# A change to a kernel

A Trainium2 kernel in raw Bass. Each change is traced through the code before it is run; then its result is given, and at the end why.

## The inputs

From the reference program:

~~~python
kernel_name = 'mk_adj_ffn_d1_adj_r2_8df035'
_drawn_inputs = setup_inputs
def setup_inputs(seed: int=0):
    np.random.seed(seed)
    _w = jnp.asarray
    def _rec_inputs():
        import jax
        import jax.numpy as jnp
        _gk = jax.random.key(seed)
        x = 4.136e-05 + 0.9999 * jax.random.normal(jax.random.fold_in(_gk, 1), (4096, 256), jnp.float32)
        _a = jax.random.bernoulli(jax.random.fold_in(_gk, 2), 0.000488281, (4096, 4096))
        _a = jnp.logical_or(_a, jnp.swapaxes(_a, -1, -2))
        _a = jnp.logical_or(_a, jnp.eye(4096, dtype=bool))
        _af = _a.astype(jnp.float32)
        adj = _af
        return (x, adj)
    x, adj = _rec_inputs()
    def _L0_gnn_setup():
        import jax, jax.numpy as jnp
        import numpy as np
        N = 8192
        D_IN = 256
        D_OUT = 256
        AVG_DEG = 32.0
        key = jax.random.key(seed)
        k1, k2, k3, k4 = jax.random.split(key, 4)
        p = AVG_DEG / N
        adjacency = (jax.random.uniform(k1, (N, N)) < p).astype(jnp.float32)
        adjacency = jnp.maximum(adjacency, adjacency.T)
        node_degree = jnp.sum(adjacency, axis=1, keepdims=True) + 1.0
        x = jax.random.normal(k2, (N, D_IN), dtype=jnp.float32)
        W = jax.random.normal(k3, (D_IN, D_OUT), dtype=jnp.float32) * (1.0 / np.sqrt(D_IN))
        b = jax.random.normal(k4, (D_OUT,), dtype=jnp.float32) * 0.01
        return {'x': x, 'adjacency': adjacency, 'node_degree': node_degree, 'W': W, 'b': b}
    _L0_gnn_all = _L0_gnn_setup()
    _L0_gnn_in = {k: v for k, v in _L0_gnn_all.items() if k in ('W', 'b')}
    del _L0_gnn_all
    def _L0_ffn_setup():
        import jax, jax.numpy as jnp
        import numpy as np
        IN_DIM = 256
        HID = 512
        E = 16
        TOPK = 2
        key = jax.random.key(seed)
        ks = jax.random.split(key, 8)
        s = 0.02
        x = jax.random.normal(ks[0], (4, 1024, IN_DIM), dtype=jnp.float32)
        Wr = jax.random.normal(ks[1], (IN_DIM, E), dtype=jnp.float32) * s
        br = jnp.zeros((E,), dtype=jnp.float32)
        W1 = jax.random.normal(ks[2], (E, IN_DIM, HID), dtype=jnp.float32) * s
        b1 = jnp.zeros((E, HID), dtype=jnp.float32)
        W2 = jax.random.normal(ks[3], (E, HID, IN_DIM), dtype=jnp.float32) * s
        b2 = jnp.zeros((E, IN_DIM), dtype=jnp.float32)
        return {'x': x, 'Wr': Wr, 'br': br, 'W1': W1, 'b1': b1, 'W2': W2, 'b2': b2}
    _L0_ffn_all = _L0_ffn_setup()
    _L0_ffn_in = {k: v for k, v in _L0_ffn_all.items() if k in ('Wr', 'br', 'W1', 'b1', 'W2', 'b2')}
    del _L0_ffn_all
    return {'x': x, 'adj': adj, 'L0_gnn_W': _L0_gnn_in['W'], 'L0_gnn_b': _L0_gnn_in['b'], 'L0_ffn_Wr': _L0_ffn_in['Wr'], 'L0_ffn_br': _L0_ffn_in['br'], 'L0_ffn_W1': _L0_ffn_in['W1'], 'L0_ffn_b1': _L0_ffn_in['b1'], 'L0_ffn_W2': _L0_ffn_in['W2'], 'L0_ffn_b2': _L0_ffn_in['b2']}
def setup_inputs(seed=0):
    import zlib
    import numpy as np
    out = dict(_drawn_inputs(seed))
    spreads = {'L0_ffn_br': (0.0, 0.287), 'L0_ffn_b1': (0.0, 0.8), 'L0_ffn_b2': (0.0, 0.272)}
    factors = {'L0_gnn_b': 8.0}
    for name, (base, spread) in spreads.items():
        noise = np.random.default_rng([zlib.crc32(name.encode()), seed]).standard_normal(out[name].shape)
        drawn = base * np.exp(spread * noise) if base else spread * noise
        out[name] = jnp.asarray(drawn.astype(out[name].dtype))
    for name, factor in factors.items():
        out[name] = (out[name] * factor).astype(out[name].dtype)
    return out
~~~

## The kernel

This version passes the check below. Parts that the changes do not touch are left out, as marked.

~~~python
from contextlib import ExitStack
import numpy as np
import concourse.bass as bass
from concourse import mybir
ALU = mybir.AluOpType
ACT = mybir.ActivationFunctionType
AX_X = mybir.AxisListType.X
F32 = mybir.dt.float32
F16 = mybir.dt.float16
I32 = mybir.dt.int32
U32 = mybir.dt.uint32
P = 128
N = 4096
D = 256
E = 16
H = 512
TOPK = 2
T = N // P
DC = D // P
HC = H // P
CH = 4
CW = N // CH
JC = CW // P
# ... lines 24 to 30 stand in the diff
TURN = 2
Q = 4
PQ = P // Q
RUN = 4
WE = 2 * (DC * H + HC * D)
EARLY = E // 2
G = 2 * CH
GRAPH = 4
XC = CH
XT = T // XC
HW = D + 2
EPS = 1e-5
CAP = N
# ... lines 44 to 47 left out
ROOM = CAP + P
PLACES = E * ROOM + P
RW = 272
SX = 2.0 ** 11
SY = 2.0 ** 9
SW = 2.0 ** 8
SH = 2.0 ** 6
def build(nc, x, adj, gnn_W, gnn_b, Wr, br, W1, b1, W2, b2, out):
    ctx = ExitStack()
    def sb(name, shape, dt):
        return ctx.enter_context(nc.sbuf_tensor(name, shape, dt))
    def sem(name):
        return ctx.enter_context(nc.semaphore(name))
# ... lines 61 to 68 stand in the diff
        return e * WE + (2 * which + part) * DC * H
    abuf = sb("abuf", [P, AB * Q * CW], F16)
    arrived = abuf[:, :].rearrange("p (k a w) -> p k a w", k=AB, a=Q)
    b1all = abuf[:, :].bitcast(F32)
    hgs = sb("hgs", [P, 2, H], F32)
    at_xg = sb("at_xg", [P, 2 * U * RW], F16)
    at = at_xg[:, 0:CH * CW].rearrange("p (c w) -> p c w", c=CH)
    wst = sb("wst", [P, 2, DC * H], F32)
    hg = [hgs[:, k, :] for k in range(2)]
    feat = sb("feat", [P, 2, TOPK, RW], F32)
    xgT = feat[:, :, 0, 0:D].bitcast(F16)
    xseT = sb("xseT", [P, 2, D], F32)
    qs = xseT[:, 0, :]
    hh = xseT[:, :, :].bitcast(F16)
    hl = sb("hl", [P, 2, DC * D], F16)
    xg = [at_xg[:, k * 2 * RW:(k + 1) * 2 * RW].bitcast(F32) for k in range(U)]
    xg16 = [g[:, 0:D].bitcast(F16) for g in xg]
# ... lines 86 to 89 left out
    wg_arrival = orows[:, 4:6, :]
    gb = orows[:, 2, :]
    gbm = sb("gbm", [P, D], F16)
    gb_ones = sb("gb_ones", [P, P], F16)
    wr = sb("wr", [P, DC, E], F32)
    brb = sb("brb", [P, E], F32)
    b2s = orows[0:E, 6, :]
    b2l = orows[0:E, 3, :].bitcast(F16)[:, 0:D]
    b2hl = sb("b2hl", [P, D], F16)
    sel = sb("sel", [P, E], F16)
    id32 = sb("id32", [P, P], F32)
    id16 = sb("id16", [P, P], F16)
    before = sb("before", [P, P], F16)
    rest = sb("rest", [P, P], F16)
    ones16 = sb("ones16", [P, P], F16)
    iota_e = sb("iota_e", [P, E], F32)
    iota_p = sb("iota_p", [P, 1], F32)
    first_block = sb("first_block", [P, E], F32)
# ... lines 108 to 120 stand in the diff
    parts = [feat[:, k, :, 0:D].bitcast(F16).rearrange("p k (v d) -> p v k d", v=2) for k in range(2)]
    rowinfo = feat[:, :, :, D:D + 2]
    pad_at = sb("pad_at", [1, E], I32)
    warm = sb("warm", [P, 1], F32)
    base = [orows[:, 7 - k, :] for k in range(2)]
    deg = sb("deg", [P, 2], F32)
    bst = sb("bst", [P, 6], F32)
    mv = sb("mv", [P, 2], F32)
    vr = sb("vr", [P, 2], F32)
    bs = sb("bs", [P, 2], F32)
    lg = sb("lg", [P, E], F32)
    ex2 = sb("ex2", [P, 1], F32)
    p8 = sb("p8", [P, 8], F32)
    i8 = sb("i8", [P, 8], U32)
    sc = sb("sc", [P, 8], F32)
    i2 = sb("i2", [P, 2], F32)
    oh = sb("oh", [P, 2, 2, E], F32)
    msk = sb("msk", [P, 2, E], F16)
    run = sb("run", [P, E], F32)
    firsts = sb("firsts", [P, E], F16)
    junk = sb("junk", [P, 2, E], F32)
    posf = sb("posf", [P, 2], F32)
    posi = sb("posi", [P, 2, 2], I32)
    ids = sb("ids", [P, T], I32)
    cnt = sb("cnt", [P, E], F32)
    nblk = sb("nblk", [P, E], F32)
    cum = sb("cum", [P, E], F32)
    tbl = sb("tbl", [P, 8], F32)
# ... lines 149 to 155 stand in the diff
    ps_X = banks[1]
# ... lines 157 to 163 stand in the diff
    q_o = banks[6:8]
    S = {}
    def ev(name):
        if name not in S:
            S[name] = sem(name)
        return S[name]
    def after(eng, name, t):
        eng.wait_ge(ev(name), t + 1)
    def passed(eng):
        eng.sem_inc(ev("passed"), 1)
    CONSTANTS = 14
    base_out = [sem(f"base_out{k}") for k in range(2)]
    x_in = [sem(f"x_in{c}") for c in range(XC)]
# ... lines 177 to 188 left out
    x_v = x.rearrange("(b n q h) d -> b q n (h d)", b=Q, q=PQ, h=2)
    adj_v = adj.rearrange("(a n i h) (b c) -> n h b i a c", a=Q, i=PQ, h=2, b=Q)
    out_v = out.rearrange("(a n i h) d -> n h a i d", a=Q, i=PQ, h=2)
    def load_adj(eng, i, k, b):
        eng.dma_start(arrived[b * PQ:(b + 1) * PQ, k % AB, :, :],
                      adj_v[bass.ds(pair(i, k), 1), k % 2, b, :, :, :].rearrange("n i a c -> i (n a) c"))\
           .then_inc(a_in[k % AB], 16)
    def load_x(eng, c, b):
        eng.dma_start(xin[b * PQ:(b + 1) * PQ, c * XT:(c + 1) * XT, :].rearrange("p (n h) d -> p n (h d)", h=2),
                      x_v[b][:, c * XT // 2:(c + 1) * XT // 2, :]).then_inc(x_in[c], 16)
# ... lines 199 to 231 left out
    def staged(slot, which):
        return wst[:, slot, :].rearrange("p (c n) -> p c n", c=(DC, HC)[which])
# ... lines 234 to 240 left out
        return isinstance(q, int) and q == 0
    def is_block(at, q, r):
        return isinstance(at[0], int) and at == (q, r)
    def in_table(q, r):
        return blk(q, r) - U
    def write_pads(eng, which):
        eng.wait_ge(ev("counted_out"), 1)
        for e in range(*PADS[which]):
            at_place = eng.value_load(pad_at[0:1, e:e + 1], min_val=e * ROOM, max_val=e * ROOM + CAP)
            eng.dma_start(rows[bass.ds(at_place, P), :], pad[:, :]).then_inc(padded[which], 16)
    def after_pads(eng, which):
        first, end = PADS[which]
        eng.wait_ge(padded[which], 16 * (end - first))
# ... lines 254 to 262 stand in the diff
            sp.dma_start(dst, src).then_inc(ev("consts_in"), 16)
        for c in (2, 3):
            for b in QUEUE[0] + QUEUE[1]:
                load_x(sp, c, b)
        def store_base(i, k):
            after(sp, "base_made", tile(i, k))
            sp.dma_start(out_v[bass.ds(pair(i, k), 1), k % 2, :, :, :].rearrange("n a i d -> (n a) i d"), base[k % 2])\
              .then_inc(base_out[k % 2], 16)
        def load_b1():
            sp.wait_ge(ev("at_made"), T * CH)
            b1_v = b1.rearrange("(c e) h -> c (e h)", c=CH).unsqueeze(1)
            n = E * H // CH
            for c in range(CH):
                sp.dma_start(b1all[:, c * n:(c + 1) * n], b1_v[c].broadcast_to([P, n])).then_inc(ev("b1_in"), 16)
        def step(i, k):
# ... lines 278 to 282 left out
            if isinstance(t, int) and t == 0:
                sp.wait_ge(ev("b2_cut"), 1)
                after(sp, "b2_zeros", 0)
                sp.dma_start(b2hl[E:2 * E, :], b2l).then_inc(ev("b2_in"), 16)
            if k % 2 == 0 and is_(t, lambda t: t < T):
                which = k // 2
                if is_(i, lambda i: i >= 1):
                    sp.wait_ge(ev("w_cut"), i * 2 + which - 1)
                sp.dma_start(staged(which, which), w_dram(i, which)).then_inc(w_in[which], 16)
        over_tiles(sp, step)
        def load_block(q, r):
            if not isinstance(q, int) or q > 0:
                after_added(sp, q - 1, r)
            if fixed(q):
                row = r * ROOM
            else:
                passed(sp)
                row = sp.value_load(tab[0:1, bass.ds(in_table(q, r), 1)], min_val=0, max_val=PLACES - P)
            sp.dma_start(xg[r], rows[bass.ds(row, P), :]).then_inc(xg_in[r], 16)
        def load_late(j):
            sp.wait_ge(ev("w_cut"), 2 * EARLY + (j - 1 if j >= 2 else 0))
            sp.dma_start(staged(j % 2, j % 2), w_dram(EARLY + j // 2, j % 2)).then_inc(w_late[j % 2], 16)
        AHEAD = 4
        def bstep(q, r):
# ... lines 307 to 309 left out
            if is_block(nxt, 0, PADS[1][0]):
                after_pads(sp, 1)
            if is_block(nxt, 1, 0):
                after(sp, "table_made", 0)
                sp.wait_ge(ev("spare_pads"), 16)
                after_pads(sp, 2)
# ... lines 316 to 319 left out
        write_pads(sp, 0)
        for odd in (0, 1):
            sp.wait_ge(listed[odd], 16 * TOPK * T // 2)
        sp.wait_ge(ev("multiplied"), T * CH)
        after_pads(sp, 0)
        for r in range(AHEAD):
            load_block(0, r)
        over_blocks(sp, bstep)
        for b in (BLOCKS - 2, BLOCKS - 1):
            after_added(sp, *divmod(b, U))
    @block.tensor
    def _(pe):
# ... lines 332 to 338 left out
        def xf_T(s, odd):
# ... lines 340 to 342 left out
            for c in range(DC):
                mm = pe.transpose(ps_X[:, c * P:(c + 1) * P], xf[:, odd, c * P:(c + 1) * P], id32[:, :])
            mm.then_inc(ev("xf_T"), 1)
        def logits(r):
# ... lines 347 to 349 left out
            for c in range(DC):
                mm = pe.matmul(ps_S[:, 0:E], xfT[:, c * P:(c + 1) * P], wr[:, c, :], start=c == 0, stop=c == DC - 1)
            mm.then_inc(ev("logits"), 1)
        def rank(v, odd):
            after(pe, "mask_made", v)
            pe.matmul(ps_P[:, 0:E], before[:, :], msk[:, odd, :], start=False, stop=True, skip_group_check=True)\
              .then_inc(ev("ranked"), 1)
        def count(v, odd):
            after(pe, "place_read", v)
            pe.matmul(ps_P[:, 0:E], rest[:, :], msk[:, odd, :], start=False, stop=True, skip_group_check=True)\
              .then_inc(ev("counted"), 1)
        def own_parts(t):
            return [part.rearrange("p n d -> p (n d)")
                    for part in (yh[:, bass.ds(t, 1), 0:D], yl[:, bass.ds(t, 1), :])]
        def own_rows(t, odd):
            for part in own_parts(t):
                pe.matmul(ps_acc[odd][:, 0:D], id16[:, :], part, start=False, stop=False)
        def neighbours(odd, j):
            c = j // JC
            w = at[:, c, :].rearrange("p (n i h) -> p n h i", n=JC // 2, h=2)[:, j % JC // 2, j % 2, :]
            both = [lambda: pe.matmul(ps_acc[odd][:, 0:D + 1], w, yh[:, j, 0:D + 1],
                                      start=j == 0, stop=j == T - 1),
                    lambda: pe.matmul(ps_acc[odd][:, 0:D], w, yl[:, j, :], start=False, stop=False)]
            if j == T - 1:
                both.reverse()
            for product in both:
# ... lines 376 to 403 stand in the diff
                    after(pe, "y_low", j)
                    neighbours(0, j)
                    if j == JC:
                        own_rows(0, 0)
                        after(pe, "gb_cut", 0)
                        after(pe, "gb_ones", 0)
                        own_product(0)
        def step(i, k):
            t, odd = tile(i, k), k % 2
            s, r = t - 1, t - 2
            has_t = is_(t, lambda t: 1 <= t < T)
            has_s = is_(s, lambda s: 0 <= s < T)
            has_r = is_(r, lambda r: 0 <= r < T)
            for g in range(G):
# ... lines 418 to 421 left out
                        after(pe, "pooled", t - 2)
                if has_t:
                    for j in range(g * JC // 2, (g + 1) * JC // 2):
                        neighbours(odd, j)
                if g == 0 and has_t:
                    own_rows(t, odd)
                    own_product(t)
                if g == 4 and has_r:
                    rank(r, odd)
                if g == 5 and has_s:
                    xf_T(s, 1 - odd)
                if g == 6 and has_r:
# ... lines 434 to 442 stand in the diff
            landed(pe, xg_in, q, r)
            for c in range(2 * DC):
                mm = pe.transpose(q_x[r % 2][:, c * P:(c + 1) * P], xg16[r][:, c * P:(c + 1) * P], id16[:, :])
            mm.then_inc(ev("tokens_T"), 1)
        expert = {}
        def expert_of(q, r):
            if fixed(q):
                return r
            return pe.value_load(tab[0:1, bass.ds(in_table(q, r) + P, 1)], min_val=0, max_val=E - 1)
        def hidden(q, r):
            e = expert[r] = expert_of(q, r)
            pe.wait_ge(ev("w_cut"), e * 2 + 2)
            after(pe, "tokens_T_copied", blk(q, r))
            n = 0
            for c in range(DC):
                high = xgT[:, r % 2, c * P:(c + 1) * P]
                low = xgT[:, r % 2, D + c * P:D + (c + 1) * P]
                wh = wall[:, bass.ds(w_at(e, 0, 0) + c * H, H)]
                wl = wall[:, bass.ds(w_at(e, 0, 1) + c * H, H)]
                for a, w in ((high, wh), (high, wl), (low, wh)):
                    mm = pe.matmul(q_h[r % 2][:, :], a, w, start=n == 0, stop=n == 3 * DC - 1)
                    n += 1
            mm.then_inc(ev("hidden"), 1)
        def hidden_T(q, r):
            after(pe, "gelued", blk(q, r))
            for c in range(HC):
                mm = pe.transpose(q_g[r % 2][:, c * P:(c + 1) * P], hg[r % 2][:, c * P:(c + 1) * P], id32[:, :])
            mm.then_inc(ev("hidden_T"), 1)
        def expert_out(q, r):
# ... lines 472 to 477 left out
            for c in range(HC):
                high, low = hh[:, r % 2, c * P:(c + 1) * P], hl[:, r % 2, c * P:(c + 1) * P]
                wh = wall[:, bass.ds(w_at(e, 1, 0) + c * D, D)]
                wl = wall[:, bass.ds(w_at(e, 1, 1) + c * D, D)]
                for a, w in ((high, wh), (high, wl), (low, wh)):
                    mm = pe.matmul(q_o[r % 2][:, 0:D], a, w, start=False, stop=n == 3 * HC - 1)
                    n += 1
            mm.then_inc(ev("expert_out"), 1)
        pe.wait_ge(ev("table_step"), 14)
        for k, c in enumerate((3, 4)):
            mm = pe.matmul(ps_R[0:1, k * P:(k + 1) * P], tbl[:, c:c + 1], id32[:, :], start=True, stop=True)
        mm.then_inc(ev("table_T"), 1)
        after(pe, "earlier_ready", 0)
        pe.matmul(ps_S[0:1, 0:P], tbl[:, 5:6], id32[:, :], start=True, stop=True).then_inc(ev("earlier_T"), 1)
# ... lines 492 to 508 left out
    def _(act):
        def cut_high_weights(i, which):
            act.wait_ge(w_in[which], i * 16 + 16)
            n = DC * H
            act.activation(wall[:, bass.ds(w_at(i, which, 0), n)], wst[:, which, :], ACT.Copy, scale=SW)\
               .then_inc(ev("w_high"), 1)
        def copy_xf_T(r):
# ... lines 516 to 518 left out
            act.activation(xfT, ps_X[:, 0:D], ACT.Copy).then_inc(ev("xf_T_copied"), 1)
        def copy_own(t):
# ... lines 521 to 523 left out
            act.activation(qs, ps_Z[:, 0:D], ACT.Copy, scale=1.0 / SY).then_inc(ev("own_copied"), 1)
        def high_part(i, k):
# ... lines 526 to 529 left out
            act.activation(parts[k % 2][:, 0, :, :], xf_twice[k % 2], ACT.Copy)\
               .then_inc(ev("high_made"), 1)
        def place_numbers(i, k):
# ... lines 533 to 535 left out
                act.wait_ge(listed[k % 2], pair(i, k) * 16 * TOPK)
            act.activation(posi[:, k % 2, :], posf[:, :], ACT.Copy).then_inc(ev("placed"), 1)
        def make_base(i, k):
            r = tile(i, k)
            if is_(r, lambda r: r >= 2):
                act.wait_ge(base_out[k % 2], pair(i, k) * 16)
            if isinstance(r, int) and r < 2:
                act.wait_ge(ev("b2_in"), 16)
            after(act, "base_scale", r)
            after(act, "base_shift", r)
            act.activation(base[k % 2], x1, ACT.Identity, scale=bs[:, 0:1], bias=bs[:, 1:2]).then_inc(ev("base_made"), 1)
        def exps(v):
            after(act, "top_l", v)
# ... lines 549 to 580 stand in the diff
        act.activation(b2hl[0:E, :], b2s, ACT.Copy, scale=SW).then_inc(ev("b2_high"), 1)
        def step(i, k):
            t = tile(i, k)
            s, r = t - 1, t - 2
            has_s = is_(s, lambda s: 0 <= s < T)
            has_r = is_(r, lambda r: 0 <= r < T)
            if has_r:
                high_part(i, k - 2)
                exps(r)
            if is_(t, lambda t: t < T):
                copy_own(t)
            if has_s:
                make_base(i, k - 1)
# ... lines 594 to 600 left out
        act.activation(warm[:, :], mhalf[:, 0:1], ACT.Gelu).then_inc(ev("gelu_warm"), 1)
# ... lines 602 to 605 left out
        def cut_high_late(j):
            act.wait_ge(w_late[j % 2], j // 2 * 16 + 16)
            n = DC * H
            a = w_at(EARLY + j // 2, j % 2, 0)
            act.activation(wall[:, a:a + n], wst[:, j % 2, :], ACT.Copy, scale=SW).then_inc(ev("w_high"), 1)
# ... lines 611 to 613 left out
        def cut_high(q, r):
            after(act, "hidden_T", blk(q, r))
            if not isinstance(q, int) or blk(q, r) >= 2:
                after(act, "expert_out", blk(q, r) - 2)
            act.activation(hh[:, r % 2, :], q_g[r % 2][:, :], ACT.Copy, scale=SH).then_inc(ev("high_cut"), 1)
        def bstep(q, r):
            prev = shift(q, r, -1)
            if exists(q, r):
                gelu(q, r)
            if exists(*prev):
                cut_high(*prev)
            if late(q, r) is not None:
                cut_high_late(late(q, r))
        over_blocks(act, bstep)
# ... lines 628 to 657 stand in the diff
        def transpose_chunk(i, k, c):
            n = tile(i, k) * CH + c
            V.wait_ge(a_in[k % AB], (tile(i, k) - k % AB) * (16 * Q // AB) + 16 * Q)
            if is_(n, lambda n: n >= CH):
                V.wait_ge(ev("multiplied"), n - CH + 1)
            V.transpose(at[:, c, :].bitcast(I32).rearrange("p (n a i) -> p a n i", a=Q, i=PQ),
                        arrived[:, k % AB, :, c * CW // CH:(c + 1) * CW // CH].bitcast(I32)
                        .rearrange("p a (n q) -> p a n q", q=PQ))\
# ... lines 666 to 689 stand in the diff
        after(V, "b2_high", 0)
        V.scalar_tensor_tensor(out=b2l, in0=b2s, scalar=SW, in1=b2hl[0:E, :],
                               op0=ALU.mult, op1=ALU.subtract).then_inc(ev("b2_cut"), 1)
        def degree(s, odd):
            V.wait_ge(ev("multiplied"), s * CH + CH)
            V.tensor_scalar(deg[:, 0:1], ps_acc[odd][:, D:D + 1], 1.0, SY, ALU.max, ALU.mult).then_inc(ev("degree"), 1)
        def one_over_degree(s):
            after(V, "degree", s)
            V.reciprocal(deg[:, 1:2], deg[:, 0:1]).then_inc(ev("dinv"), 1)
        def pool_y(s, odd):
            after(V, "own_copied", s)
            after(V, "dinv", s)
            V.scalar_tensor_tensor(out=pooled[:, :], in0=ps_acc[odd][:, 0:D], scalar=deg[:, 1:2], in1=qs,
                                   op0=ALU.mult, op1=ALU.add).then_inc(ev("pooled"), 1)
        def residual(s):
# ... lines 705 to 707 left out
            V.scalar_tensor_tensor(out=x1, in0=pooled[:, :], scalar=0.0,
                                   in1=xin[:, bass.ds(s, 1), :].rearrange("p n d -> p (n d)"),
                                   op0=ALU.max, op1=ALU.add).then_inc(ev("x1_made"), 1)
        def x1_stats(s):
            after(V, "x1_made", s)
            V.bn_stats(bst[:, :], x1).then_inc(ev("x1_stats"), 1)
# ... lines 714 to 717 left out
        def x1_var(s):
            after(V, "x1_aggr", s)
            V.tensor_scalar(vr[:, 0:1], mv[:, 1:2], EPS, SX ** -2, ALU.add, ALU.mult).then_inc(ev("x1_var"), 1)
        def cut_low_weights(i, which):
            after(V, "w_high", i * 2 + which)
            n = DC * H
            V.scalar_tensor_tensor(out=wall[:, bass.ds(w_at(i, which, 1), n)], in0=wst[:, which, :], scalar=SW,
                                   in1=wall[:, bass.ds(w_at(i, which, 0), n)],
                                   op0=ALU.mult, op1=ALU.subtract).then_inc(ev("w_cut"), 1)
        def norm_x1(s, odd):
# ... lines 728 to 733 left out
            V.tensor_scalar(bs[:, 0:1], vr[:, 1:2], 1.0 / SX, 1.0, ALU.mult, ALU.add).then_inc(ev("base_scale"), 1)
            V.tensor_scalar(bs[:, 1:2], mv[:, 0:1], vr[:, 1:2], -1.0 / SX, ALU.mult, ALU.mult).then_inc(ev("base_shift"), 1)
            V.tensor_scalar(xf[:, odd, :], x1, mv[:, 0:1], vr[:, 1:2], ALU.subtract, ALU.mult)\
             .then_inc(ev("xf_made"), 1)
        def add_router_bias(r):
            after(V, "logits", r)
            V.scalar_tensor_tensor(out=lg[:, :], in0=ps_S[:, 0:E], scalar=1.0 / SX, in1=brb[:, :],
                                   op0=ALU.mult, op1=ALU.add).then_inc(ev("lg_made"), 1)
# ... lines 742 to 758 left out
        def mask(r, odd):
# ... lines 760 to 762 left out
            V.tensor_tensor(msk[:, odd, :], oh[:, odd, 0, :], oh[:, odd, 1, :], ALU.add).then_inc(ev("mask_made"), 1)
        def put_places(i, j):
            v, odd = tile(i, j), j % 2
            after(V, "ranked", v)
            V.tensor_tensor(junk[:, :, :], oh[:, odd, :, :], ps_P[:, 0:E].unsqueeze(1).broadcast_to([P, 2, E]), ALU.mult)\
             .then_inc(ev("place_read"), 1)
            after(V, "exps_made", v)
            V.tensor_scalar(sc[:, 0:1], ex2[:, :], 1.0, 1e-9, ALU.add, ALU.max).then_inc(ev("top_sum"), 1)
# ... lines 771 to 775 left out
            V.tensor_reduce(posf[:, :], junk[:, :, :], AX_X, ALU.add).then_inc(ev("place_sum"), 1)
# ... lines 777 to 781 left out
            V.tensor_scalar(rowinfo[:, odd, 0, 1:2], sc[:, 1:2], 1.0 / (SH * SW), None, ALU.mult)\
             .then_inc(ev("weight0_put"), 1)
            V.tensor_scalar(rowinfo[:, odd, 1, 1:2], ex2[:, :], sc[:, 1:2], 1.0 / (SH * SW), ALU.mult, ALU.mult)\
             .then_inc(ev("weight_put"), 1)
        V.wait_ge(ev("constants"), CONSTANTS)
        V.wait_ge(ev("consts_in"), 16 * len(consts))
        V.tensor_scalar(odd_p[:, :], iota_p[:, :], 0.5, -0.25, ALU.mult, ALU.add).then_inc(ev("odd_step"), 1)
        after(V, "odd_step", 0)
        V.tensor_scalar(odd_p[:, :], odd_p[:, :], 2.0 ** 23, None, ALU.add).then_inc(ev("odd_step"), 1)
        after(V, "odd_step", 1)
        V.tensor_scalar(odd_p[:, :], odd_p[:, :], 2.0 ** 23, -2.0, ALU.subtract, ALU.mult).then_inc(ev("odd_step"), 1)
        after(V, "odd_step", 2)
        V.tensor_scalar(odd_p[:, :], odd_p[:, :], iota_p[:, 0:1], None, ALU.add).then_inc(ev("odd_step"), 1)
# ... lines 795 to 841 left out
        V.tensor_copy(pad_at[:, :], ps_P[0:1, 0:E]).then_inc(ev("counted_out"), 1)
        V.tensor_copy(run[:, :], ps_P[:, 0:E]).then_inc(ev("run_copied"), 1)
        after(V, "run_copied", 0)
        V.tensor_scalar(cnt[:, :], run[:, :], P / 2 - 0.5, 1.0 / P, ALU.add, ALU.mult).then_inc(ev("table_step"), 1)
        V.wait_ge(ev("table_step"), 1)
        V.tensor_scalar(cnt[:, :], cnt[:, :], 2.0 ** 23, None, ALU.add).then_inc(ev("table_step"), 1)
        V.wait_ge(ev("table_step"), 2)
        V.scalar_tensor_tensor(out=nblk[:, :], in0=cnt[:, :], scalar=2.0 ** 23, in1=first_block[:, :],
                               op0=ALU.subtract, op1=ALU.subtract).then_inc(ev("table_step"), 1)
# ... lines 851 to 856 left out
        V.tensor_tensor(tmp3, tri, nblk[:, :].unsqueeze(1).broadcast_to([P, E, E]), ALU.mult)\
         .then_inc(ev("table_step"), 1)
        V.wait_ge(ev("table_step"), 5)
        V.tensor_reduce(cum[:, :], tmp3, AX_X, ALU.add).then_inc(ev("table_step"), 1)
# ... lines 861 to 863 left out
        V.tensor_reduce(tbl[:, 0:1], cum[:, :], AX_X, ALU.add).then_inc(ev("table_step"), 1)
        V.tensor_tensor_reduce(out=junk[:, 0, :], in0=cum[:, :], in1=nblk[:, :], scale=1.0, scalar=0.0,
                               op0=ALU.mult, op1=ALU.add, accum_out=tbl[:, 1:2]).then_inc(ev("table_step"), 1)
        V.wait_ge(ev("table_step"), 9)
        V.tensor_scalar(tbl[:, 4:5], tbl[:, 0:1], float(E - 1), None, ALU.min).then_inc(ev("table_step"), 1)
        V.tensor_scalar(tbl[:, 6:7], tbl[:, 0:1], float(EARLY), float(P), ALU.is_lt, ALU.mult)\
         .then_inc(ev("table_step"), 1)
        V.tensor_scalar(tbl[:, 2:3], iota_p[:, 0:1], tbl[:, 1:2], float(P), ALU.subtract, ALU.mult)\
         .then_inc(ev("table_step"), 1)
        V.wait_ge(ev("table_step"), 12)
        V.scalar_tensor_tensor(out=tbl[:, 3:4], in0=tbl[:, 0:1], scalar=float(ROOM), in1=tbl[:, 2:3],
                               op0=ALU.mult, op1=ALU.add).then_inc(ev("table_step"), 1)
        V.wait_ge(ev("table_step"), 13)
        V.tensor_scalar(tbl[:, 3:4], tbl[:, 3:4], tbl[:, 6:7], float(E * ROOM), ALU.add, ALU.min)\
# ... lines 878 to 880 left out
        V.tensor_scalar(tbl[:, 5:6], tbl[:, 1:2], odd_p[:, 0:1], 0.5, ALU.add, ALU.mult)\
         .then_inc(ev("earlier_step"), 1)
        after(V, "earlier_step", 0)
        V.tensor_scalar(tbl[:, 5:6], tbl[:, 5:6], -0.25, 2.0 ** 23, ALU.add, ALU.add).then_inc(ev("earlier_step"), 1)
        after(V, "earlier_step", 1)
        V.tensor_scalar(tbl[:, 5:6], tbl[:, 5:6], 2.0 ** 23, 16.0, ALU.subtract, ALU.mult)\
         .then_inc(ev("earlier_step"), 1)
        after(V, "earlier_step", 2)
        V.tensor_scalar(tbl[:, 5:6], tbl[:, 5:6], 16.0 * U / 2, None, ALU.add).then_inc(ev("earlier_ready"), 1)
# ... lines 890 to 907 left out
        def bias1(q, r, e):
# ... lines 909 to 911 left out
            V.scalar_tensor_tensor(out=hg[r % 2], in0=q_h[r % 2][:, :], scalar=1.0 / (SX * SW),
                                   in1=b1all[:, bass.ds(e * H, H)],
                                   op0=ALU.mult, op1=ALU.add).then_inc(ev("biased"), 1)
        def cut_low(q, r):
            after(V, "high_cut", blk(q, r))
            V.scalar_tensor_tensor(out=hl[:, r % 2, :], in0=q_g[r % 2][:, :], scalar=SH, in1=hh[:, r % 2, :],
                                   op0=ALU.mult, op1=ALU.subtract).then_inc(ev("low_cut"), 1)
        def weigh(q, r):
# ... lines 920 to 922 left out
            V.tensor_scalar(orow[r], q_o[r % 2][:, 0:D], info[r][:, 1:2].bitcast(F32), None, ALU.mult)\
             .then_inc(ev("weighted"), 1)
        def cut_low_late(j):
            after(V, "w_high", 2 * EARLY + j)
            n = DC * H
            a, b = w_at(EARLY + j // 2, j % 2, 0), w_at(EARLY + j // 2, j % 2, 1)
            V.scalar_tensor_tensor(out=wall[:, b:b + n], in0=wst[:, j % 2, :], scalar=SW, in1=wall[:, a:a + n],
                                   op0=ALU.mult, op1=ALU.subtract).then_inc(ev("w_cut"), 1)
# ... lines 931 to 934 left out
                e = expert_of(q, r)
            if exists(*nxt):
                copy_tokens_T(*nxt)
            if exists(q, r):
                bias1(q, r, e)
            if exists(*prev):
                cut_low(*prev)
            if exists(*prev2):
                weigh(*prev2)
            if late(q, r) is not None:
                cut_low_late(late(q, r))
        over_blocks(V, bstep)
# ... lines 947 to 959 stand in the diff
        L.affine_select(out=before[:, :], in_=ones16[:, :], compare_op=ALU.is_gt, fill=0.0, base=0,
                        pattern=[[1, P]], channel_multiplier=-1).then_inc(ev("constants"), 1)
        L.iota(iota_e[:, :], [[1, E]], base=0, channel_multiplier=0, allow_small_or_imprecise_dtypes=True)\
         .then_inc(ev("constants"), 1)
# ... lines 964 to 973 stand in the diff
         .then_inc(ev("p_run"), 1)
        after(L, "p_run", 0)
        L.affine_select(out=run[:, :], in_=run[:, :], compare_op=ALU.is_ge, fill=0.0, base=0,
                        pattern=[[0, E]], channel_multiplier=-1).then_inc(ev("p_run"), 1)
        after(L, "p_run", 1)
        L.tensor_copy(firsts[:, :], run[:, :]).then_inc(ev("constants"), 1)
        for half in (0, 1):
# ... lines 981 to 987 stand in the diff
        L.iota(pad[:, D:D + 1].bitcast(I32), [[0, 1]], base=N, channel_multiplier=1).then_inc(ev("pad_made"), 1)
        L.memset(sel[:, :], 0.0).then_inc(ev("sel_made"), 1)
        for k in range(2):
# ... lines 991 to 1011 stand in the diff
        L.memset(tri, 1.0).then_inc(ev("tri_ones"), 1)
        after(L, "tri_ones", 0)
        L.affine_select(out=tri, in_=tri, compare_op=ALU.is_ge, fill=0.0, base=0,
                        pattern=[[1, E], [-1, E]], channel_multiplier=0).then_inc(ev("tri_made"), 1)
        def more_adj(i, k):
            t = tile(i, k)
            if is_(t, lambda t: t >= AB):
                L.wait_ge(ev("at_made"), t * CH - (AB - 1) * CH)
            for b in range(Q):
                load_adj(L, i, k, b)
        def rstd1(s):
            after(L, "x1_var", s)
            L.tensor_tensor(vr[:, 1:2], vr[:, 0:1], mhalf[:, 0:1], ALU.pow).then_inc(ev("x1_rstd"), 1)
        def low_part(s, odd):
            after(L, "high_made", s)
            L.tensor_tensor(parts[odd][:, 1, :, :], xf_twice[odd], parts[odd][:, 0, :, :], ALU.subtract)\
# ... lines 1028 to 1052 left out
        def add_results(q, r):
# ... lines 1054 to 1063 left out
            L.indirect_dma_start(out, bass.IndirectOffsetOnAxis(ap=info[r][:, 0:1].bitcast(U32), axis=0),
                                 orow[r], None, bounds_check=N - 1, oob_is_err=False, compute_op=ALU.add)\
# ... lines 1066 to 1076 left out
def kernel(**inputs):
# ... lines 1078 to 1087 left out
    for i, (shape, dtype) in enumerate(_OUTS):
# ... lines 1089 to 1092 left out
    got = tuple(r.results[0][f"out_{i}_dram"] for i in range(len(_OUTS)))
    return got[0]
~~~

## The check

Each version is built for the chip and then run in the instruction-level simulator with its race detector on. The run must end, and the outputs must be finite and agree with the reference within bounds. A version can fail by a data race, a semaphore race, a deadlock, NaN or inf, wrong values, a read of memory that it has not written, or a refusal by the build. The simulator fills memory that was never written with NaN and refuses most reads of bytes that still belong to an earlier tile. The race detector takes semaphore waits and drains, with what follows from them, as order. Queue order serves between TensorE's matmuls and transposes, except in the row-tile case below; on another engine it does not order a compute instruction's write after an earlier compute instruction's read, whatever the distance. It also counts as data races, when nothing orders them, two engines on one PSUM bank and 32-partition quadrant, reads included; two matmuls from different row tiles of one tiling mode into one bank and quadrant; and two Pool instructions in which different Q7 cores both read or both write the same 16 partitions, the cores being counted from each operand's start partition. A wait on an engine's compute instruction covers its earlier compute instructions. Most reads of SBUF or PSUM bytes last written under another tensor's name are refused, padding included.

## Change 1, to the kernel above

~~~diff
--- before.py
+++ after.py
@@ -24,7 +24,8 @@
 AB = 4
 DEPTH = 2
 LAG = 6
-XR = 4
+GROUPS = ((0, 2), (2, 5), (5, 8)) + tuple((n, n + 4) for n in range(8, 32, 4))
+LEAD = 5
 SG = 2.0 ** 8
 QUEUE = ((0, 1), (2, 3))
 PADS = ((0, 4), (4, 8), (8, 16))
@@ -61,8 +62,8 @@
     rows = nc.dram_tensor("rows", (PLACES, RW), F32, kind="Internal").ap()
     wall = sb("wall", [P, EARLY * WE + 2 * T * D + T * (HW + D)], F16)
     xin = wall[:, EARLY * WE:EARLY * WE + 2 * T * D].bitcast(F32).rearrange("p (n d) -> p n d", d=D)
-    xn = wall[:, 0:2 * XR * D].bitcast(F32).rearrange("p (n d) -> p n d", d=D)
-    xnT = wall[:, 2 * XR * D:2 * (XR + 2) * D].bitcast(F32).rearrange("p (n d) -> p n d", d=D)
+    xT = wall[:, 0:4 * D].bitcast(F32).rearrange("p (n d) -> p n d", d=D)
+    one_dth = wall[:, 4 * D:4 * D + 2 * P].bitcast(F32)
     yparts = wall[:, EARLY * WE + 2 * T * D:].rearrange("p (n w) -> p n w", w=HW + D)
     yh, yl = yparts[:, :, 0:HW], yparts[:, :, HW:HW + D]
     def w_at(e, which, part):
@@ -108,13 +109,10 @@
     mhalf = sb("mhalf", [P, XT], F32)
     xf = sb("xf", [P, 2, D], F32)
     xf_twice = [xf[:, k, :].unsqueeze(1).broadcast_to([P, TOPK, D]) for k in range(2)]
-    mean = sb("mean", [P, T], F32)
     rstd = sb("rstd", [P, T], F32)
-    st6 = sb("st6", [P, XC, XT, 6], F32)
-    var8 = sb("var8", [P, XC, XT], F32)
-    dif8 = sb("dif8", [P, XT], F32)
-    minus = sb("minus", [P, T], F32)
-    shift0 = sb("shift0", [P, T], F32)
+    st6 = sb("st6", [P, T, 6], F32)
+    var = sb("var", [P, T], F32)
+    dif = sb("dif", [P, T], F32)
     pooled = sb("pooled", [P, D], F32)
     x1 = orows[:, 0, :]
     xfT = orows[:, 1, :]
@@ -149,7 +147,7 @@
     tab = pooled[0:1, :].bitcast(I32)
     earlier = xf[0:1, 0, 0:P].bitcast(I32)
     odd_p = sb("odd_p", [P, 1], F32)
-    tri = st6.rearrange("p c k s -> p (c k s)").bitcast(F16)[:, 0:E * E].rearrange("p (e f) -> p e f", f=E)
+    tri = st6.rearrange("p n s -> p (n s)").bitcast(F16)[:, 0:E * E].rearrange("p (e f) -> p e f", f=E)
     tmp3 = orows[:, 0, :].rearrange("p (e f) -> p e f", f=E)
     banks = [ctx.enter_context(nc.psum_tensor(f"bank{i}", [P, 512], F32)) for i in range(8)]
     ps_P = banks[0]
@@ -157,7 +155,8 @@
     ps_acc = banks[2:4]
     ps_Z, ps_S, ps_R = banks[5:8]
     ps_xT = (banks[4], banks[1])
-    ps_Y = (banks[6], banks[7])
+    ps_Y = (banks[6], banks[7], banks[3])
+    ps_mean = banks[5]
     q_x = [b[:, :].bitcast(F16) for b in banks[0:2]]
     q_h = banks[2:4]
     q_g = banks[4:6]
@@ -254,9 +253,9 @@
     block = ctx.enter_context(nc.Block())
     @block.sync
     def _(sp):
+        sp.dma_start(wg_arrival, gnn_W.rearrange("(c p) n -> p c n", p=P)).then_inc(ev("w_gnn_in"), 16)
         for b in QUEUE[0]:
             load_x(sp, 0, b)
-        sp.dma_start(wg_arrival, gnn_W.rearrange("(c p) n -> p c n", p=P)).then_inc(ev("w_gnn_in"), 16)
         for b in QUEUE[0]:
             load_x(sp, 1, b)
         for dst, src in consts:
@@ -376,28 +375,40 @@
                 mm = product()
             if (j + 1) % JC == 0:
                 mm.then_inc(ev("multiplied"), 1)
+        def column_means():
+            pe.wait_ge(ev("w_gnn_in"), 16)
+            after(pe, "one_dth", 0)
+            for c in range(DC):
+                mm = pe.matmul(ps_mean[:, 0:D], one_dth, wg_arrival[:, c, :], start=c == 0, stop=c == DC - 1)
+            mm.then_inc(ev("w_means"), 1)
         def x_T(n):
-            after(pe, "x_normed", n)
+            if n % XT == 0:
+                pe.wait_ge(x_in[n // XT], 16 * Q)
             if n >= 2:
                 after(pe, "x_T_copied", n - 2)
             for c in range(DC):
-                mm = pe.transpose(ps_xT[n % 2][:, c * P:(c + 1) * P], xn[:, n % XR, c * P:(c + 1) * P], id32[:, :])
+                mm = pe.transpose(ps_xT[n % 2][:, c * P:(c + 1) * P], xin[:, n, c * P:(c + 1) * P], id32[:, :])
             mm.then_inc(ev("x_T"), 1)
         def x_times_W(n):
             after(pe, "x_T_copied", n)
-            if n >= 2:
-                after(pe, "y_low", n - 2)
+            if n >= 3:
+                after(pe, "y_low", n - 3)
             for c in range(DC):
-                mm = pe.matmul(ps_Y[n % 2][:, 0:D], xnT[:, n % 2, c * P:(c + 1) * P], wg_arrival[:, c, :],
+                mm = pe.matmul(ps_Y[n % 3][:, 0:D], xT[:, n % 2, c * P:(c + 1) * P], wg_arrival[:, c, :],
                                start=c == 0, stop=c == DC - 1)
             mm.then_inc(ev("y_made"), 1)
         def first_tile():
             for n in range(T + LAG):
                 if n < T:
                     x_T(n)
+                if n == 1:
+                    after(pe, "w_centred", 0)
                 if 0 <= n - 1 < T:
                     x_times_W(n - 1)
                 j = n - LAG
+                if j == 0:
+                    pe.wait_ge(ev("constants"), CONSTANTS)
+                    pe.matmul(ps_P[:, 0:E], ones16[:, :], firsts[:, :], start=True, stop=True)
                 if j >= 0:
                     if j % JC == 0:
                         pe.wait_ge(ev("at_made"), j // JC + 1)
@@ -434,9 +445,8 @@
                     count(r, odd)
                 if g == 7 and has_s:
                     logits(s)
-        pe.wait_ge(ev("constants"), CONSTANTS)
-        pe.wait_ge(ev("w_gnn_in"), 16)
-        pe.matmul(ps_P[:, 0:E], ones16[:, :], firsts[:, :], start=True, stop=True)
+        column_means()
+        pe.wait_ge(ev("p_id32"), 2)
         first_tile()
         over_tiles(pe, step)
         def tokens_T(q, r):
@@ -549,32 +559,26 @@
             if is_(v, lambda v: v >= 1):
                 after(act, "weight_put", v - 1)
             act.activation(ex2[:, :], p8[:, 0:1], ACT.Exp, scale=-1.0, bias=p8[:, 1:2]).then_inc(ev("exps_made"), 1)
-        def normalize(n):
-            if n % XT == 0:
-                after(act, "x_shift", n // XT)
-            if n >= XR:
-                after(act, "x_T", n - XR)
-            act.activation(xn[:, n % XR, :], xin[:, n, :], ACT.Identity, scale=rstd[:, n:n + 1], bias=shift0[:, n:n + 1])\
-               .then_inc(ev("x_normed"), 1)
         def copy_x_T(n):
             after(act, "x_T", n)
             if n >= 2:
                 after(act, "y_made", n - 2)
-            act.activation(xnT[:, n % 2, :], ps_xT[n % 2][:, 0:D], ACT.Copy).then_inc(ev("x_T_copied"), 1)
+            act.activation(xT[:, n % 2, :], ps_xT[n % 2][:, 0:D], ACT.Copy).then_inc(ev("x_T_copied"), 1)
         def high_y(n):
+            for g, (first, _) in enumerate(GROUPS):
+                if n == first:
+                    after(act, "rstd_made", g)
             after(act, "y_made", n)
-            act.activation(yh[:, n, 0:D], ps_Y[n % 2][:, 0:D], ACT.Copy, scale=SY).then_inc(ev("y_high"), 1)
+            act.activation(yh[:, n, 0:D], ps_Y[n % 3][:, 0:D], ACT.Identity, scale=rstd[:, n:n + 1]).then_inc(ev("y_high"), 1)
         for c in (0, 1):
             for b in QUEUE[1]:
                 load_x(act, c, b)
-        for n in range(T + 2):
+        for n in range(T + 1):
             if n < T:
-                normalize(n)
+                copy_x_T(n)
             if 0 <= n - 1 < T:
-                copy_x_T(n - 1)
-            if 0 <= n - 2 < T:
-                high_y(n - 2)
-            if n == 2:
+                high_y(n - 1)
+            if n == T // 4:
                 act.wait_ge(ev("consts_in"), 16 * len(consts))
                 act.activation(gbm[:, :], gb, ACT.Copy, scale=SG).then_inc(ev("gb_high"), 1)
         after(act, "b2_zeros", 0)
@@ -628,30 +632,31 @@
     @block.vector
     def _(dve):
         V = dve
-        def stats_of(c, k):
-            if k == 0:
-                V.wait_ge(x_in[c], 16 * Q)
-            V.bn_stats(st6[:, c, k, :], xin[:, c * XT + k, :]).then_inc(ev("bn"), 1)
-        def stats(c):
-            after(V, "bn", c * XT + XT - 1)
-            m_e, m_o = st6[:, c, :, 1], st6[:, c, :, 4]
-            v_e, v_o = st6[:, c, :, 2], st6[:, c, :, 5]
-            V.tensor_tensor(mean[:, c * XT:(c + 1) * XT], m_e, m_o, ALU.add).then_inc(ev("mean_sum"), 1)
-            V.tensor_tensor(dif8[:, :], m_e, m_o, ALU.subtract).then_inc(ev("dif"), 1)
-            V.tensor_tensor(var8[:, c, :], v_e, v_o, ALU.add).then_inc(ev("var_sum"), 1)
-            after(V, "mean_sum", c)
-            V.tensor_scalar(minus[:, c * XT:(c + 1) * XT], mean[:, c * XT:(c + 1) * XT], -0.5, None, ALU.mult)\
-             .then_inc(ev("minus_made"), 1)
-            after(V, "minus_made", c)
-            after(V, "dif", c)
-            V.tensor_tensor(dif8[:, :], dif8[:, :], dif8[:, :], ALU.mult).then_inc(ev("dif2"), 1)
-            after(V, "dif2", c)
-            after(V, "var_sum", c)
-            V.scalar_tensor_tensor(out=var8[:, c, :], in0=dif8[:, :], scalar=D / 4.0, in1=var8[:, c, :],
-                                   op0=ALU.mult, op1=ALU.add).then_inc(ev("var_made"), 1)
-            after(V, "var_made", c)
-            V.tensor_scalar(var8[:, c, :], var8[:, c, :], 1.0 / D, EPS, ALU.mult, ALU.add)\
-             .then_inc(ev("var_ready"), 1)
+        def centre_W():
+            after(V, "w_means", 0)
+            for c in range(DC):
+                mm = V.tensor_tensor(wg_arrival[:, c, :], wg_arrival[:, c, :], ps_mean[:, 0:D], ALU.subtract)
+            mm.then_inc(ev("w_centred"), 1)
+        def stats_of(n):
+            if n % XT == 0:
+                V.wait_ge(x_in[n // XT], 16 * Q)
+            V.bn_stats(st6[:, n, :], xin[:, n, :]).then_inc(ev("bn"), 1)
+        def variance(g):
+            first, end = GROUPS[g]
+            cols = slice(first, end)
+            after(V, "bn", end - 1)
+            V.tensor_tensor(dif[:, cols], st6[:, cols, 1], st6[:, cols, 4], ALU.subtract).then_inc(ev("dif"), 1)
+            V.tensor_tensor(var[:, cols], st6[:, cols, 2], st6[:, cols, 5], ALU.add).then_inc(ev("var_sum"), 1)
+            after(V, "dif", g)
+            V.tensor_tensor(dif[:, cols], dif[:, cols], dif[:, cols], ALU.mult).then_inc(ev("dif2"), 1)
+            after(V, "var_sum", g)
+            V.tensor_scalar(var[:, cols], var[:, cols], 1.0 / D / SY ** 2, EPS / SY ** 2, ALU.mult, ALU.add)\
+             .then_inc(ev("var_eps"), 1)
+            after(V, "dif2", g)
+            after(V, "var_eps", g)
+            V.scalar_tensor_tensor(out=var[:, cols], in0=dif[:, cols], scalar=0.25 / SY ** 2, in1=var[:, cols],
+                                   op0=ALU.mult, op1=ALU.add).then_inc(ev("var_ready"), 1)
+        V.memset(one_dth, 1.0 / D).then_inc(ev("one_dth"), 1)
         V.memset(b2hl[:, :], 0.0).then_inc(ev("b2_zeros"), 1)
         V.memset(gb_ones[:, :], SY / SG / (P // 2)).then_inc(ev("gb_ones"), 1)
         V.memset(yh[:, :, D:D + 2], 1.0).then_inc(ev("ones_made"), 1)
@@ -666,24 +671,23 @@
              .then_inc(ev("at_made"), 1)
         def low_y(n):
             after(V, "y_high", n)
-            V.scalar_tensor_tensor(out=yl[:, n, :], in0=ps_Y[n % 2][:, 0:D], scalar=SY, in1=yh[:, n, 0:D],
+            V.scalar_tensor_tensor(out=yl[:, n, :], in0=ps_Y[n % 3][:, 0:D], scalar=rstd[:, n:n + 1], in1=yh[:, n, 0:D],
                                    op0=ALU.mult, op1=ALU.subtract).then_inc(ev("y_low"), 1)
-        for k in range(XT):
-            stats_of(0, k)
-        stats(0)
-        for c in range(XC):
-            if c > 0:
-                transpose_chunk(0, 0, c)
-            for k in range(XT):
-                if c + 1 < XC and k < XT // 2:
-                    stats_of(c + 1, 2 * k)
-                    stats_of(c + 1, 2 * k + 1)
-                if c + 1 < XC and k == XT // 2:
-                    stats(c + 1)
-                low_y(c * XT + k)
-                if c == 0 and k == 3:
-                    transpose_chunk(0, 0, 0)
-            if c == 0:
+        def stats_up_to(n):
+            stats_of(n)
+            for g, (_, end) in enumerate(GROUPS):
+                if n == end - 1:
+                    variance(g)
+        centre_W()
+        for n in range(LEAD):
+            stats_up_to(n)
+        for n in range(T):
+            low_y(n)
+            if n + LEAD < T:
+                stats_up_to(n + LEAD)
+            if n % XT == XT // 2:
+                transpose_chunk(0, 0, n // XT)
+            if n == T // 4 + 2:
                 after(V, "gb_high", 0)
                 V.scalar_tensor_tensor(out=gbm[P // 2:P, :], in0=gb[P // 2:P, :], scalar=SG, in1=gbm[P // 2:P, :],
                                        op0=ALU.mult, op1=ALU.subtract).then_inc(ev("gb_cut"), 1)
@@ -947,13 +951,14 @@
     @block.gpsimd
     def _(pool):
         L = pool
-        for b in range(Q):
-            load_adj(L, 0, 0, b)
-        L.memset(ones16[:, :], 1.0).then_inc(ev("p_ones16"), 1)
         L.memset(id32[:, :], 0.0).then_inc(ev("p_id32"), 1)
         L.wait_ge(ev("p_id32"), 1)
         L.affine_select(out=id32[:, :], in_=id32[:, :], compare_op=ALU.not_equal, fill=1.0, base=0,
                         pattern=[[-1, P]], channel_multiplier=1).then_inc(ev("p_id32"), 1)
+        L.memset(mhalf[:, :], -0.5).then_inc(ev("constants"), 1)
+        for b in range(Q):
+            load_adj(L, 0, 0, b)
+        L.memset(ones16[:, :], 1.0).then_inc(ev("p_ones16"), 1)
         L.wait_ge(ev("p_id32"), 2)
         L.tensor_copy(id16[:, :], id32[:, :]).then_inc(ev("constants"), 1)
         L.wait_ge(ev("p_ones16"), 1)
@@ -964,10 +969,10 @@
         L.iota(iota_p[:, :], [[0, 1]], base=0, channel_multiplier=1, allow_small_or_imprecise_dtypes=True)\
          .then_inc(ev("constants"), 1)
         for a in range(Q):
-            L.wait_ge(ev("constants"), 4 + a)
+            L.wait_ge(ev("constants"), 5 + a)
             L.iota(ids[a * PQ:(a + 1) * PQ, :], [[2 * PQ, T // 2], [1, 2]], base=a * CW, channel_multiplier=2)\
              .then_inc(ev("constants"), 1)
-        L.wait_ge(ev("constants"), 4 + Q)
+        L.wait_ge(ev("constants"), 5 + Q)
         L.affine_select(out=rest[:, :], in_=ones16[:, :], compare_op=ALU.is_ge, fill=0.0, base=0,
                         pattern=[[-1, P]], channel_multiplier=1).then_inc(ev("constants"), 1)
         L.iota(run[:, :], [[ROOM, E]], base=0, channel_multiplier=0, allow_small_or_imprecise_dtypes=True)\
@@ -981,7 +986,6 @@
             L.iota(first_block[:, half * EARLY:E - EARLY + half * EARLY], [[ROOM // P, EARLY]],
                    base=half * EARLY * ROOM // P + 1 - half, channel_multiplier=0,
                    allow_small_or_imprecise_dtypes=True).then_inc(ev("constants"), 1)
-        L.memset(mhalf[:, :], -0.5).then_inc(ev("constants"), 1)
         L.memset(pad[:, :], 0.0).then_inc(ev("pad_zero"), 1)
         L.memset(feat[:, :, :, D:RW], 0.0).then_inc(ev("constants"), 1)
         after(L, "pad_zero", 0)
@@ -991,21 +995,16 @@
             L.wait_ge(ev("sel_made"), 1 + k)
             L.affine_select(out=sel[:, :], in_=sel[:, :], compare_op=ALU.not_equal, fill=SH, base=-E * k,
                             pattern=[[-1, E]], channel_multiplier=1).then_inc(ev("sel_made"), 1)
-        def rstd0(c):
-            after(L, "var_ready", c)
-            cols = slice(c * XT, (c + 1) * XT)
-            L.tensor_tensor(rstd[:, cols], var8[:, c, :], mhalf[:, :], ALU.pow).then_inc(ev("rstd_made"), 1)
-            after(L, "rstd_made", c)
-            after(L, "minus_made", c)
-            L.tensor_tensor(shift0[:, cols], minus[:, cols], rstd[:, cols], ALU.mult).then_inc(ev("x_shift"), 1)
-        rstd0(0)
-        for b in range(Q):
-            load_adj(L, 0, 1, b)
-        rstd0(1)
-        for b in range(Q):
-            load_adj(L, 0, 2, b)
-        rstd0(2)
-        rstd0(3)
+        def rstd0(g):
+            cols = slice(*GROUPS[g])
+            after(L, "var_ready", g)
+            L.tensor_tensor(rstd[:, cols], var[:, cols], mhalf[:, 0:cols.stop - cols.start], ALU.pow)\
+             .then_inc(ev("rstd_made"), 1)
+        for g in range(len(GROUPS)):
+            rstd0(g)
+            if g in (3, 5):
+                for b in range(Q):
+                    load_adj(L, 0, (g - 1) // 2, b)
         after(L, "pad_made", 0)
         L.dma_start(rows[E * ROOM:PLACES, :], pad[:, :]).then_inc(ev("spare_pads"), 16)
         L.wait_ge(ev("constants"), CONSTANTS)
~~~

### Trace

1. Hunks in diff order.
 - `XR` goes; `GROUPS`, `LEAD = 5` arrive.
 - `xn`, `xnT` become `xT` (wall f16 0..1023) and `one_dth` (1024..1279).
 - `mean`, `var8`, `dif8`, `minus`, `shift0` go; `st6` is [P, 32, 6], with `var`, `dif` [P, 32]. `tri` views the new `st6`.
 - `ps_Y` gains bank 3; `ps_mean` is bank 5.
 - sync: `wg_arrival` loads first.
 - tensor: `column_means`; `x_T` reads `xin`; `x_times_W` rotates over three banks; the `ps_P` start moves to `j == 0`.
 - scalar: `normalize` goes; `high_y` scales by `rstd`; the loop has T + 1 trips.
 - vector: `centre_W`, per-group `variance`, new order of stats, `low_y`, transposes.
 - gpsimd: `id32` and `mhalf` move first, `constants` waits shift by one, `rstd0` runs per group with adjacency loads after g = 3 and 5.

2. Arithmetic. `column_means` gives every partition sum_k W[k,n]/D, accumulated over both c. `centre_W` subtracts it, and x(W − 1·m) equals (x − mean(x))W. The removed variance was (v_e + v_o + D/4·dif²)/D + EPS. The new one is (v_e + v_o)/D/SY² + EPS/SY² + 0.25·dif²/SY², the same divided by SY². Power −0.5 gives SY/std, which replaces `scale=SY` in both `high_y` and `low_y`. The scale agrees.

3. Are `one_dth` and `xT` sized and written first? 4D = 1024 f16 is 512 f32, two rows of 256; 2P = 256 f16 is 128 f32, a 128×128 stationary operand. DVE's `V.memset(one_dth, 1.0 / D)` increments `one_dth`, and `column_means` waits for it and `w_gnn_in`. Growth is none: 2048 + 1024 f16 shrink to 1280, inside expert 0's space. Expert 0's high weights overwrite 0..1023 from ACT, after ACT passed `y_made` 31, so PE's last `xT` read is done. The low cut overwrites 1024..2047 from DVE, which passed `w_means`.

4. Is `wg_arrival` safe in place? DVE waits `w_means`, incremented on the last mean matmul, which itself followed the DMA wait. PE reads the centred W only after `after(pe, "w_centred", 0)` at n = 1, before `x_times_W(0)`. The increment sits on the second subtract and covers the first. Each subtract has one PSUM input. PE's later use of bank 5 follows that same wait; bank 5 closes.

5. Do the transposes hold? `x_T(0)` waits `x_in[0]` ≥ 64, four loads of 16: two from SP, two from ACT. The same wait recurs at n = 8, 16, 24. `id32` is ready by `p_id32` ≥ 2. `x_T(n)` writes bank 4 or 1 after copy n−2; `copy_x_T(n)` writes `xT[n % 2]` after `y_made` n−2. At n = 31, `x_times_W(31)` waits copy 31, so bank 1 is free when `xf_T` writes `ps_X`.

6. Three-bank rotation. n = 0, 1, 2 use banks 6, 7, 3; n = 3 returns to 6 after `y_low` 0. `low_y` waits `y_high`, so DVE and ACT never share a bank on one n, and ACT's read of bank 6 for n = 3 needs `y_made` 3, after `y_low` 0. Is bank 3, `ps_acc[1]`, still being read when tile 1 starts it? Its last use is n = 29, and `first_tile` waits `y_low` j up to j = 31. Banks 6 and 7 (n = 30, 31) close by that wait too. The accumulator of tile 0 is bank 2 alone.

7. Groups: (0,2), (2,5), (5,8), then six of four columns, nine in all. DVE runs stats 0..4 first, so groups 0 and 1 are issued before `low_y(0)`. Group 2 ends at stats 7, after `low_y(2)`, before `low_y(5)`. Group (8,12) ends at stats 11, after `low_y(6)`. Group (28,32) ends at stats 31, after `low_y(26)`. Each variance therefore precedes its first consumer. Within a group, `dif`, `var_sum`, `var_eps`, `dif2` waits order each read after its write, and the columns are disjoint between groups. ACT waits `rstd_made` g at n = first; DVE's pointer scalar read follows `y_high`, so it inherits that order.

8. Deadlock between PE, ACT, DVE? Trip n of PE needs copy n−1, `y_low` n−4 and `y_low` n−6. ACT runs copy n then `high_y(n−1)`. `low_y(n−4)` needs `y_made` n−4, issued at PE trip n−3. Transposes come after `low_y` 4, 12, 20, 28. PE wants `at_made` 1, 2, 3, 4 at trips 6, 14, 22, 30, by which time `x_times_W` 5, 13, 21, 29 are issued. Each chunk's predecessor is available. `gb_high` follows `high_y(7)`; `gb_cut` follows `low_y(10)`; PE wants it at j = 8, trip 14. No cycle appears.

9. The moved `ps_P` start. It waits `constants` ≥ 14 at trip 6. Pool's order is `mhalf` 1, `id16` 2, `before` 3, `iota_e` 4, `iota_p` 5, `ids` 6..9, `rest` 10, `firsts` 11, `first_block` 12..13, `feat` 14. All come before `rstd0(0)` on Pool, and nothing printed there waits on PE. The waits 5 + a and 9 match. All these increments come from one engine, so no other increment can meet them. Bank 0 has no other writer in `first_tile`, and `rank` comes later on the PE queue.

10. Pool reads. `rstd0` reads `mhalf[:, 0:2..4]`, within its 8 columns; the write is covered by `constants` ≥ 5 on Pool itself. The power's `var` input comes after `var_ready`. The adjacency loads are (3−1)//2 = 1 and (5−1)//2 = 2, as before, and their slots 1 and 2 are first uses. `tri` needs 256 f16 of 384; Pool's memset follows `var_ready` of group 8, and thus every DVE read of `st6`.

11. Is any operand illegal? `ACT.Identity` takes a [P,1] fp32 SBUF scale with a PSUM input, legal by the Trainium skill's ScalarE page (pointer scale, PSUM operands), and with no bias argument, as the unchanged `ACT.Gelu` call also has none. The pow on Pool touches SBUF only. `y` times 512 stays in the low thousands, inside fp16. fp32 matmuls with fp32 stationary operands write fp32 PSUM.

12. Removed names. No printed surviving line uses `XR`, `mean`, `minus`, `shift0`, `var8` or `x_normed`; omitted lines cannot be checked. SBUF and the number of semaphores shrink.

13. Forecast: a pass. The riskiest new access is bank 3 shared between `ps_Y[2]` and `ps_acc[1]`; `after(pe, "y_low", j)` up to j = 31 closes it. The in-place centring of W is closed by `w_means` and `w_centred`. The remaining doubt lies in omitted lines.

Verdict before the run: it passes the check (chance of passing: 88 in 100).

### Result

The version passed the check. It also gave the right result on a Trainium2 chip.

## Why change 1 passed

A near version failed with a data race:

~~~text
RaceCondition: Single-core race (core 0)
WRITE(abuf) without proper synchronization with prior op WRITE(abuf) that updates a_in3 to 16, but this WRITE only waited on a_in3 >= 0. Both are SDMA packets (numbered per (queue, engine) ring, over the whole run, in the order their producers registered them): prior is packets on SWDGE queue 0 (qPoolDynamic) engines 0,1,2,3,4,5,6,7,8,9,10,11,12,13,14,15 (#12 on engine 0); current is packets on SWDGE queue 0 (qPoolDynamic) engines 0,1,2,3,4,5,6,7,8,9,10,11,12,13,14,15 (#17 on engine 0): same ring (engine 0), but no packet from #12 up to (not including) #17 carries DMB or WB, and a bit on the l [cut]
[cut]
~~~

From that version to this one:

~~~diff
--- before.py
+++ after.py
@@ -651,8 +651,9 @@
             V.tensor_tensor(dif[:, cols], dif[:, cols], dif[:, cols], ALU.mult).then_inc(ev("dif2"), 1)
             after(V, "var_sum", g)
-            V.tensor_scalar(var[:, cols], var[:, cols], 1.0 / D, EPS, ALU.mult, ALU.add).then_inc(ev("var_eps"), 1)
+            V.tensor_scalar(var[:, cols], var[:, cols], 1.0 / D / SY ** 2, EPS / SY ** 2, ALU.mult, ALU.add)\
+             .then_inc(ev("var_eps"), 1)
             after(V, "dif2", g)
             after(V, "var_eps", g)
-            V.scalar_tensor_tensor(out=var[:, cols], in0=dif[:, cols], scalar=0.25, in1=var[:, cols],
+            V.scalar_tensor_tensor(out=var[:, cols], in0=dif[:, cols], scalar=0.25 / SY ** 2, in1=var[:, cols],
                                    op0=ALU.mult, op1=ALU.add).then_inc(ev("var_ready"), 1)
         V.memset(one_dth, 1.0 / D).then_inc(ev("one_dth"), 1)
@@ -998,10 +999,9 @@
             cols = slice(*GROUPS[g])
             after(L, "var_ready", g)
-            L.tensor_tensor(rstd[:, cols], var[:, cols], mhalf[:, 0:cols.stop - cols.start], ALU.pow).then_inc(ev("rstd_raw"), 1)
-            after(L, "rstd_raw", g)
-            L.tensor_scalar(rstd[:, cols], rstd[:, cols], SY, None, ALU.mult).then_inc(ev("rstd_made"), 1)
+            L.tensor_tensor(rstd[:, cols], var[:, cols], mhalf[:, 0:cols.stop - cols.start], ALU.pow)\
+             .then_inc(ev("rstd_made"), 1)
         for g in range(len(GROUPS)):
             rstd0(g)
-            if g in (3, 5, 7):
+            if g in (3, 5):
                 for b in range(Q):
                     load_adj(L, 0, (g - 1) // 2, b)
~~~

The easiest place to break was the regrouped Pool loop, which had to keep exactly one load per adjacency slot. `if g in (3, 5):` with `load_adj(L, 0, (g - 1) // 2, b)` yields tiles 1 and 2, four loads each. Together with the early tile 0, this is the same set the earlier kernel issued before its steady loop, so tile 3 is left to that loop.

The near version also had g = 7, which gives (7 − 1) // 2 = 3: a load of tile 3 into slot 3 on `a_in3`. Its message names two writes of `abuf`, both on the Pool queue; the prior brings `a_in3` to 16 and the current waited only for 0. The second write is likely `more_adj` for tile 3, because it waits only under `t >= AB`, which is false for 3 with `AB = 4`; the call site is left out.

The deciding rule is stated by both the message and the Trainium skill on DMA: one ring does not order two DMAs' writes; a completion wait does. The other differing lines only fold `SY` into the variance, and the message does not touch them.

The other risks close as well: three-bank reuse by `y_low` n−3, centred W by `w_centred`, and `rstd` by `rstd_made`.

The trace in hindsight. The forecast was right. Step 10 met the deciding place: loads 1 and 2, "as before", into slots first used there. It did not ask what a load of tile 3 would meet, which is the near version's fault. Steps 6 and 7 recount correctly: bank 3 is last used at n = 29, and nine groups each precede their first consumer. Step 12 rested partly on left-out lines for surviving uses of removed names, and the fp16 range in step 11 was an estimate; the passing result settles both for the simulator, and the right result on the chip for this run.

To carry over. When a prologue's DMA loads are redistributed over a new loop, list each slot it fills and compare with the first slot the steady loop fills unguarded; the ring alone does not order a second DMA write to the same bytes of a slot, and a completion wait does.
